# A change to a kernel

A Trainium2 kernel in Tile for eight cores. Each change is traced through the code before it is run; then its result is given, and at the end why.

## The inputs

From the reference program:

~~~python
kernel_name = 'mk_xattn_ffn_d1_seqx_r4_57e658'
~~~

The reference program's inputs, by name, type and shape, before any split over the cores:

~~~text
x: bfloat16 [4, 512, 256]
ctx_1024: bfloat16 [4, 1601, 256]
L0_xattn_Wq: bfloat16 [256, 256]
L0_xattn_bq: bfloat16 [256]
L0_xattn_Wk: bfloat16 [256, 256]
L0_xattn_bk: bfloat16 [256]
L0_xattn_Wv: bfloat16 [256, 256]
L0_xattn_bv: bfloat16 [256]
L0_xattn_Wo: bfloat16 [256, 256]
L0_xattn_bo: bfloat16 [256]
L0_ffn_gate_w: bfloat16 [8, 256]
L0_ffn_w_up: bfloat16 [8, 768, 256]
L0_ffn_w_down: bfloat16 [8, 256, 384]
L0_ffn_sg_gate: bfloat16 [384, 256]
L0_ffn_sg_up: bfloat16 [384, 256]
L0_ffn_sg_down: bfloat16 [256, 384]
~~~

## The kernel

This version passes the check below.

~~~python
from concourse import bass, mybir
from concourse.masks import make_identity
F32 = mybir.dt.float32
BF = mybir.dt.bfloat16
I32 = mybir.dt.int32
ACTF = mybir.ActivationFunctionType
ALU = mybir.AluOpType
def input_shard_spec():
    b = ("core_a", "core_b")
    return {"x": (b, None, None), "ctx_1024": (b, None, None)}
def kernel(tc, ins, outs):
    nc = tc.nc
    out = outs[0]
    x_d = ins["x"]
    ctx_d = ins["ctx_1024"]
    import contextlib
    with contextlib.ExitStack() as st:
        cst = st.enter_context(tc.sbuf_pool(name="cst", bufs=1))
        wk = st.enter_context(tc.sbuf_pool(name="wk", bufs=2))
        hp = st.enter_context(tc.sbuf_pool(name="hp", bufs=3))
        po = st.enter_context(tc.psum_pool(name="po", bufs=1))
        pa = contextlib.ExitStack()
        ps = pa.enter_context(tc.psum_pool(name="ps", bufs=3))
        ET = mybir.EngineType
        startup = contextlib.ExitStack()
        startup.enter_context(tc.manual_schedule(engines={ET.Pool, ET.PE, ET.DVE, ET.Activation}))
        warm = cst.tile([128, 512], BF, name="warm")
        nc.vector.memset(warm[:], 0.0)
        par_v = nc.vector.snap(nc.vector.partition_id() & 1)
        xa = cst.tile([128, 2, 2, 256], BF, name="xa")
        nc.sync.dma_start(out=xa[:], in_=x_d[0].rearrange("(t p two) d -> p t two d", t=2, p=128, two=2))
        ctxT = cst.tile([128, 2, 512], BF, name="ctxT")
        wnat = {}
        def load_w(n, eng):
            t = cst.tile([128, 2, 256], BF, name="nat" + n)
            eng.dma_start(out=t[:], in_=ins["L0_xattn_" + n].rearrange("(c p) d -> p c d", p=128))
            wnat[n] = t
        load_w("Wk", nc.sync)
        load_w("Wq", nc.sync)
        load_w("Wv", nc.sync)
        nc.sync.dma_start_transpose(out=ctxT[:], in_=ctx_d[0, 0:512, :])
        bqkv = cst.tile([128, 3, 2], BF, name="bqkv")
        bo_bc = cst.tile([128, 256], BF, name="bo_bc")
        gate_n = cst.tile([8, 256], BF, name="gate_n")
        WoT = cst.tile([128, 2, 256], BF, name="WoT")
        nc.sync.dma_start_transpose(out=WoT[:], in_=ins["L0_xattn_Wo"][:, :])
        nc.sync.dma_start(out=bo_bc[:], in_=ins["L0_xattn_bo"][None, :].to_broadcast([128, 256]))
        nc.sync.dma_start(out=gate_n[:], in_=ins["L0_ffn_gate_w"][:, :])
        def load_b(i, n):
            nc.gpsimd.dma_start(out=bqkv[:, i, :], in_=ins["L0_xattn_" + n].rearrange("(c p) -> p c", p=128))
        acw = cst.tile([128, 1], F32, name="acw")
        nc.vector.memset(acw[:], 0.0)
        nc.scalar.activation(out=acw[:], in_=acw[:], func=ACTF.Exp)
        hm = cst.tile([128, 8], F32, name="hm")
        nc.gpsimd.memset(hm[:], 1.0)
        nc.gpsimd.affine_select(out=hm[:], in_=hm[:], compare_op=ALU.is_ge, fill=0.0, base=0,
                                pattern=[[-16, 8]], channel_multiplier=1)
        nc.gpsimd.affine_select(out=hm[:], in_=hm[:], compare_op=ALU.is_ge, fill=0.0, base=15,
                                pattern=[[16, 8]], channel_multiplier=-1)
        hmB = cst.tile([128, 8, 128], BF, name="hmB")
        nc.vector.tensor_copy(out=hmB[:], in_=hm[:].unsqueeze(2).to_broadcast([128, 8, 128]))
        ident = cst.tile([128, 128], BF, name="ident")
        make_identity(nc, ident[:])
        mhalf = cst.tile([128, 2], F32, name="mhalf")
        nc.gpsimd.memset(mhalf[:], -0.5)
        load_b(0, "bk")
        load_b(1, "bq")
        M01 = cst.tile([128, 2, 64], BF, name="M01")
        nc.gpsimd.memset(M01[:], 1.0)
        nc.gpsimd.affine_select(out=M01[:], in_=M01[:], compare_op=ALU.is_ge, fill=0.0, base=0,
                                pattern=[[1, 2], [2, 64]], channel_multiplier=-1)
        PT = [cst.tile([128, 16, 256], BF, name="PT0"), cst.tile([128, 16, 512], BF, name="PT1")]
        V1 = cst.tile([128, 4, 16, 17], BF, name="V1")
        nc.vector.memset(V1[:, :, :, 16:17], 1.0)
        wg, wu, wd = [], [], []
        guT = cst.tile([128, 2, 384], BF, name="sgT")
        uuT = cst.tile([128, 2, 384], BF, name="suT")
        ddT = cst.tile([128, 3, 256], BF, name="sdT")
        nc.sync.dma_start_transpose(out=guT[:], in_=ins["L0_ffn_sg_gate"][:, :])
        nc.sync.dma_start_transpose(out=uuT[:], in_=ins["L0_ffn_sg_up"][:, :])
        nc.sync.dma_start_transpose(out=ddT[:], in_=ins["L0_ffn_sg_down"][:, :])
        wg.append(guT[:, :, :]); wu.append(uuT[:, :, :]); wd.append(ddT[:, :, :])
        upv = ins["L0_ffn_w_up"].rearrange("e r d -> (e r) d")
        dnv = ins["L0_ffn_w_down"].rearrange("e r d -> (e r) d")
        for e in range(0, 8, 2):
            upT = cst.tile([128, 2, 1536], BF, name=f"upT{e}")
            dnT = cst.tile([128, 3, 512], BF, name=f"dnT{e}")
            nc.sync.dma_start_transpose(out=upT[:], in_=upv[e * 768:(e + 2) * 768, :])
            nc.sync.dma_start_transpose(out=dnT[:], in_=dnv[e * 256:(e + 2) * 256, :])
            for k in range(2):
                wg.append(upT[:, :, k * 768:k * 768 + 384])
                wu.append(upT[:, :, k * 768 + 384:k * 768 + 768])
                wd.append(dnT[:, :, k * 256:(k + 1) * 256])
        def layernorm(src, dst, tag):
            mv = wk.tile([128, 2], F32, name="mv", tag="mv" + tag)
            st6 = wk.tile([128, 6], F32, name="st", tag="st" + tag)
            nc.vector.bn_stats(out=st6[:], in_=src)
            yield
            nc.vector.bn_aggr(out=mv[:], in_=st6[:])
            ve = wk.tile([128, 1], F32, name="ve", tag="ve" + tag)
            nc.vector.tensor_scalar(out=ve[:], in0=mv[:, 1:2], scalar1=1e-5, scalar2=None, op0=ALU.add)
            rstd = wk.tile([128, 1], F32, name="rstd", tag="rs" + tag)
            nc.gpsimd.tensor_tensor(out=rstd[:], in0=ve[:], in1=mhalf[:, 0:1], op=ALU.pow)
            yield
            nc.vector.tensor_scalar(out=dst, in0=src, scalar1=mv[:, 0:1], scalar2=rstd[:],
                                    op0=ALU.subtract, op1=ALU.mult)
            yield
        pw = ps.tile([128, 512], F32, name="pw", tag="s")
        def fill(n):
            for _ in range(n):
                nc.tensor.matmul(pw[:], warm[:, 0:128], warm[:], start=True, stop=True)
        WT = {"Wo": WoT}
        def wtrans(n, eng):
            p = ps.tile([128, 2, 256], BF, name="ptr", tag="s")
            for c in range(2):
                for o in range(2):
                    nc.tensor.transpose(p[:, c, o * 128:(o + 1) * 128], wnat[n][:, o, c * 128:(c + 1) * 128], ident[:])
            t = cst.tile([128, 2, 256], BF, name="T" + n)
            if eng is nc.scalar:
                nc.scalar.copy(out=t[:], in_=p[:])
            else:
                nc.vector.tensor_copy(out=t[:], in_=p[:])
            WT[n] = t
        KT = cst.tile([128, 2, 512], BF, name="KT")
        QTs = cst.tile([128, 2, 2, 128], BF, name="QTs")
        QTm = cst.tile([128, 2, 2, 8, 128], BF, name="QTm")
        b32 = cst.tile([128, 2, 2], F32, name="b32")
        def kproj(o):
            p = ps.tile([128, 512], F32, name="pk", tag="s")
            for c in range(2):
                nc.tensor.matmul(p[:], WT["Wk"][:, c, o * 128:(o + 1) * 128], ctxT[:, c, :], start=c == 0, stop=c == 1)
            nc.scalar.activation(out=KT[:, o, :], in_=p[:], func=ACTF.Identity, bias=b32[:, 0, o:o + 1])
        v_t = {}
        def vevac(kt2, eng):
            (eng.copy if eng is nc.scalar else eng.tensor_copy)(
                out=V1[:, 2 * kt2:2 * kt2 + 2, :, 0:16], in_=v_t[kt2][:].rearrange("p k (h d) -> p k h d", h=16))
        def vproj(kt2):
            p = (po if kt2 else ps).tile([128, 2, 256], F32, name="pv", tag="m" if kt2 else "s")
            for k in range(2):
                kt = kt2 * 2 + k
                for c in range(2):
                    nc.tensor.matmul(p[:, k, :], ctxT[:, c, kt * 128:(kt + 1) * 128], WT["Wv"][:, c, :], start=c == 0, stop=c == 1)
            v_t[kt2] = p
        xn = cst.tile([128, 2, 256], BF, name="xn")
        xnT = cst.tile([128, 2, 2, 128], BF, name="xnT")
        xsel = [xa[:, t, bass.ds(par_v, 1), :][:, 0, :] for t in range(2)]
        pq = [None, None]
        def xtrans(t):
            p = (po if t else ps).tile([128, 2, 128], BF, name="pxt", tag="m" if t else "s")
            for c in range(2):
                nc.tensor.transpose(p[:, c, :], xn[:, t, c * 128:(c + 1) * 128], ident[:])
            nc.vector.tensor_copy(out=xnT[:, t, :, :], in_=p[:])
        def qproj(t):
            pq[t] = (po if t else ps).tile([128, 2, 128], F32, name="pq", tag="m" if t else "s")
            for o in range(2):
                for c in range(2):
                    nc.tensor.matmul(pq[t][:, o, :], WT["Wq"][:, c, o * 128:(o + 1) * 128], xnT[:, t, c, :], start=c == 0, stop=c == 1)
        def qs(t, o):
            nc.vector.tensor_scalar(out=QTs[:, t, o, :], in0=pq[t][:, o, :], scalar1=b32[:, 1, o:o + 1], scalar2=0.25,
                                    op0=ALU.add, op1=ALU.mult)
        def qm(t, o, m0):
            nc.vector.tensor_tensor(out=QTm[:, t, o, m0:m0 + 4, :], in0=QTs[:, t, o, None, :].to_broadcast([128, 4, 128]),
                                    in1=hmB[:, m0:m0 + 4, :], op=ALU.mult)
        fill(4)
        pw = ps.tile([128, 512], F32, name="pw2", tag="s")
        fill(2)
        ln0 = layernorm(xsel[0], xn[:, 0, :], "a0")
        ln1 = layernorm(xsel[1], xn[:, 1, :], "a1")
        next(ln0)
        next(ln0)
        load_b(2, "bv")
        wtrans("Wk", nc.vector)
        wtrans("Wq", nc.scalar)
        next(ln0)
        next(ln1)
        wtrans("Wv", nc.scalar)
        xtrans(0)
        next(ln1)
        nc.vector.tensor_copy(out=b32[:], in_=bqkv[:, 0:2, :])
        kproj(0)
        qproj(0)
        qs(0, 0)
        qs(0, 1)
        qm(0, 0, 0)
        kproj(1)
        nc.gpsimd.memset(PT[0][:, :, 0:64], 0.0)
        par_p = nc.gpsimd.snap(nc.gpsimd.partition_id() & 1)
        bvT = cst.tile([128, 2, 128], BF, name="bvT")
        nc.gpsimd.tensor_copy(out=bvT[:], in_=bqkv[:, 2, :].unsqueeze(2).to_broadcast([128, 2, 128]))
        nc.gpsimd.memset(PT[1][:, :, 0:64], 0.0)
        xb = cst.tile([128, 2, 256], F32, name="xb")
        for t in range(2):
            nc.gpsimd.tensor_tensor(out=xb[:, t, :], in0=xa[:, t, bass.ds(par_p, 1), :][:, 0, :], in1=bo_bc[:], op=ALU.add)
        o_ps = [None, None]
        s_t = {}
        def korder(t):
            return [1, 0] if t == 0 else [3, 2, 0, 1]
        def heads(t, i):
            return slice(4 * i, 4 * i + 4) if t == 0 else slice(2 * i, 2 * i + 2)
        def scores(t, i):
            s = ps.tile([128, 2, 512], F32, name="s", tag="s")
            s_t[t, i] = s
            for n, kt in enumerate(korder(t)):
                lo = 64 if n == 0 else 0
                c0, c1 = max(0, 128 * n - 64), 128 * n + 64
                for g in range(2):
                    h = (4 * i + 2 * g) if t == 0 else 2 * i + g
                    c, m = h // 8, h % 8
                    lhs = KT[:, c, kt * 128:(kt + 1) * 128]
                    if t == 0:
                        nc.tensor.matmul(s[:, g, 0:384].rearrange("p (h q) -> p h q", h=2)[:, :, c0:c1], lhs,
                                         QTm[:, 0, c, m:m + 2, lo:128], start=True, stop=True)
                    else:
                        nc.tensor.matmul(s[:, g, c0:c1], lhs, QTm[:, 1, c, m, lo:128], start=True, stop=True)
        def soft(t, i):
            s = s_t.pop((t, i))
            P = PT[t][:, heads(t, i), :]
            if t == 0:
                nc.scalar.activation(out=P[:, :, 64:256].rearrange("p (g h) q -> p g h q", g=2),
                                     in_=s[:, :, 0:384].rearrange("p g (h q) -> p g h q", h=2), func=ACTF.Exp)
            else:
                nc.scalar.activation(out=P[:, :, 64:512], in_=s[:, :, 0:448], func=ACTF.Exp)
            D = P[:, :, 64:192].rearrange("p h (b q) -> p h b q", b=2)
            (nc.gpsimd if t else nc.vector).tensor_tensor(out=D, in0=D, in1=M[:, None, None, :].to_broadcast([128, 4 - 2 * t, 2, 64]),
                                                          op=ALU.mult)
        def pv(t, i):
            ko = korder(t)
            for h in range(16)[heads(t, i)]:
                for n, kt in enumerate(ko):
                    nc.tensor.matmul(o_ps[t][:, h, :], PT[t][:, h, 128 * n:128 * n + 128], V1[:, kt, h, :],
                                     start=n == 0, stop=n == len(ko) - 1)
        x1 = [cst.tile([128, 256], F32, name=f"x1_{t}") for t in range(2)]
        xT = [cst.tile([128, 2, 128], BF, name=f"xT{t}") for t in range(2)]
        xh = [cst.tile([128, 2, 128], BF, name=f"xh{t}") for t in range(2)]
        xs = [cst.tile([128, 2, 8, 128], BF, name=f"xs{t}") for t in range(2)]
        gT = cst.tile([128, 2, 8], BF, name="gT")
        def gate_trans():
            p = po.tile([128, 2, 8], BF, name="pg", tag="m")
            for c in range(2):
                nc.tensor.transpose(p[:, c, :], gate_n[:, c * 128:(c + 1) * 128], ident[0:8, 0:8])
            nc.vector.tensor_scalar(out=gT[:], in0=p[:], scalar1=-1.0, scalar2=None, op0=ALU.mult)
        safe = cst.tile([128, 2], BF, name="safe")
        def post(t, On=None):
            if On is None:
                o = o_ps[t]
                r = wk.tile([128, 16], F32, name="r", tag=f"r{t}")
                nc.vector.reciprocal(out=r[:], in_=o[:, :, 16])
                yield "r"
                On = wk.tile([128, 16, 16], BF, name="On", tag=f"On{t}")
                nc.vector.tensor_tensor(out=On[:], in0=o[:, :, 0:16], in1=r[:].unsqueeze(2).to_broadcast([128, 16, 16]), op=ALU.mult)
                ge = wk.tile([128, 16], F32, name="ge", tag=f"ge{t}")
                nc.vector.tensor_scalar(out=ge[:], in0=r[:], scalar1=1e-25, scalar2=None, op0=ALU.is_ge)
                nc.vector.scalar_tensor_tensor(out=ge[:], in0=r[:], scalar=1e25, in1=ge[:], op0=ALU.is_le, op1=ALU.mult,
                                               accum_out=safe[:, t:t + 1])
                yield "On"
            p = po.tile([128, 2, 128], BF, name="pOT", tag="m")
            Of = On[:].rearrange("p h d -> p (h d)")
            for c in range(2):
                nc.tensor.transpose(p[:, c, :], Of[:, c * 128:(c + 1) * 128], ident[:])
            OT = wk.tile([128, 2, 128], BF, name="OT", tag=f"OT{t}")
            nc.vector.tensor_copy(out=OT[:], in_=p[:])
            yield "OT"
            p = po.tile([128, 256], F32, name="pwo", tag="m")
            for c in range(2):
                nc.tensor.matmul(p[:], bvT[:, c, :], WT["Wo"][:, c, :], start=c == 0, stop=False)
            for c in range(2):
                nc.tensor.matmul(p[:], OT[:, c, :], WT["Wo"][:, c, :], start=False, stop=c == 1)
            nc.vector.tensor_tensor(out=x1[t][:], in0=p[:], in1=xb[:, t, :], op=ALU.add)
            yield "x1"
            x2 = wk.tile([128, 256], BF, name="x2", tag=f"x2_{t}")
            ln = layernorm(x1[t][:], x2[:], f"b{t}")
            next(ln)
            yield "bn"
            next(ln)
            yield "aggr"
            next(ln)
            yield "x2"
            p = po.tile([128, 2, 128], BF, name="px2", tag="m")
            for c in range(2):
                nc.tensor.transpose(p[:, c, :], x2[:, c * 128:(c + 1) * 128], ident[:])
            nc.vector.tensor_copy(out=xT[t][:], in_=p[:])
            yield "xT"
            nc.vector.tensor_scalar(out=xh[t][:], in0=xT[t][:], scalar1=0.5, scalar2=None, op0=ALU.mult)
            yield "xh"
            p = po.tile([128, 8], F32, name="plg", tag="m")
            for c in range(2):
                nc.tensor.matmul(p[:], xT[t][:, c, :], gT[:, c, :], start=c == 0, stop=c == 1)
            mx = wk.tile([128, 8], F32, name="mx", tag=f"mx{t}")
            nc.vector.max(out=mx[:], in_=p[:])
            ex = wk.tile([128, 8], F32, name="ex", tag=f"ex{t}")
            nc.scalar.activation(out=ex[:], in_=p[:], func=ACTF.Exp, bias=mx[:, 7:8], scale=-1.0)
            yield "max"
            em = wk.tile([128, 8], F32, name="em", tag=f"em{t}")
            sm = wk.tile([128, 1], F32, name="sm", tag=f"sm{t}")
            nc.vector.scalar_tensor_tensor(out=em[:], in0=p[:], scalar=mx[:, 6:7], in1=ex[:], op0=ALU.is_le, op1=ALU.mult,
                                           accum_out=sm[:])
            rs = wk.tile([128, 1], F32, name="rsm", tag=f"rsm{t}")
            nc.vector.reciprocal(out=rs[:], in_=sm[:])
            yield "em"
            comb = wk.tile([128, 8], F32, name="comb", tag=f"cb{t}")
            nc.vector.tensor_scalar(out=comb[:], in0=em[:], scalar1=rs[:], scalar2=0.5, op0=ALU.mult, op1=ALU.mult)
            yield "comb"
            D = wk.tile([128, 8, 128], BF, name="D", tag=f"D{t}")
            for q in range(2):
                for e in range(4 * q, 4 * q + 4):
                    nc.vector.tensor_scalar(out=D[:, e, :], in0=ident[:], scalar1=comb[:, e:e + 1], scalar2=None, op0=ALU.mult)
                yield "D"
                for c in range(2):
                    p = pf.tile([128, 512], F32, name="pxs", tag="gu")
                    nc.tensor.matmul(p[:], x2[:, c * 128:(c + 1) * 128],
                                     D[:, 4 * q:4 * q + 4, :].rearrange("p e q -> p (e q)"), start=True, stop=True)
                    ov = xs[t][:, c, 4 * q:4 * q + 4, :].rearrange("p e q -> p (e q)")
                    if c == 1 or t == 0:
                        nc.vector.tensor_copy(out=ov, in_=p[:])
                    else:
                        nc.scalar.copy(out=ov, in_=p[:])
                yield "xs"
        y_all = cst.tile([128, 2, 256], BF, name="y_all")
        every = cst.tile([128, 2, 8, 256], BF, name="every")
        y_ps = [None, None]
        h_t = {}
        g_t = {}
        def gu(t, e):
            ss = [pf.tile([128, 512], F32, name="ff", tag="gu") for b in range(2)]
            for b, (w, rhs) in enumerate(((wg[e], xT[t][:]), (wu[e], xh[t][:] if e == 0 else xs[t][:, :, e - 1, :]))):
                for h in range(3):
                    for c in range(2):
                        nc.tensor.matmul(ss[b][:, h * 128:(h + 1) * 128], w[:, c, h * 128:(h + 1) * 128], rhs[:, c, :],
                                         start=c == 0, stop=c == 1)
            th = hp.tile([128, 384], BF, name="th", tag="th")
            nc.scalar.activation(out=th[:], in_=ss[0][:, 0:384], func=ACTF.Tanh, scale=0.5)
            ub = hp.tile([128, 384], BF, name="ub", tag="ub")
            nc.scalar.copy(out=ub[:], in_=ss[1][:, 0:384])
            g_t[t, e] = ss[0], th, ub
        def glu1(t, e):
            g, th, ub = g_t.pop((t, e))
            a = hp.tile([128, 384], BF, name="a", tag="a")
            nc.vector.scalar_tensor_tensor(out=a[:], in0=th[:], scalar=1.0, in1=g[:, 0:384], op0=ALU.add, op1=ALU.mult)
            g_t[t, e] = a, ub
        def glu2(t, e):
            a, ub = g_t.pop((t, e))
            hh = hp.tile([128, 384], BF, name="hh", tag="hh")
            nc.vector.tensor_tensor(out=hh[:], in0=a[:], in1=ub[:], op=ALU.mult)
            h_t[t, e] = hh
        def down(t, e):
            if e == 0:
                y_ps[t] = po.tile([128, 256], F32, name="y", tag="oy")
            hh = h_t.pop((t, e))
            for h in range(3):
                nc.tensor.matmul(y_ps[t][:], hh[:, h * 128:(h + 1) * 128], wd[e][:, h, :],
                                 start=e == 0 and h == 0, stop=e == 8 and h == 2)
            if e == 8:
                nc.vector.tensor_tensor(out=y_all[:, t, :], in0=y_ps[t][:], in1=x1[t][:], op=ALU.add)
        ones = cst.tile([128, 2], BF, name="ones")
        nc.gpsimd.memset(ones[:], 1.0)
        def count_safe():
            p = po.tile([1, 2], F32, name="pcnt", tag="m")
            nc.tensor.matmul(p[:], ones[:, 0:1], safe[:], start=True, stop=True)
            n_safe = cst.tile([1, 1], I32, name="n_safe")
            with nc.allow_low_precision("counts"):
                nc.vector.reduce_sum(out=n_safe[:], in_=p[:], axis=mybir.AxisListType.X)
            return n_safe
        def exact_attention(t):
            nk = 256 * (t + 1)
            am = cst.tile([128, 2, 512], F32, name="am")
            nc.gpsimd.memset(am[:], 0.0)
            nc.gpsimd.affine_select(out=am[:], in_=am[:], compare_op=ALU.is_ge, fill=-3e38, base=256 * t,
                                    pattern=[[1, 2], [-1, 512]], channel_multiplier=2)
            On = wk.tile([128, 16, 16], BF, name="On", tag=f"On{t}")
            for h in range(16):
                c, m = h // 8, h % 8
                p = pf.tile([128, 512], F32, name="es", tag="gu")
                nc.tensor.matmul(p[:, 0:nk], QTm[:, t, c, m, :], KT[:, c, 0:nk], start=True, stop=True)
                sm = wk.tile([128, 512], F32, name="sm_", tag="esm")
                nc.vector.tensor_tensor(out=sm[:, 0:nk], in0=p[:, 0:nk], in1=am[:, bass.ds(par_v, 1), 0:nk][:, 0, :], op=ALU.add)
                mx = wk.tile([128, 2], F32, name="emx", tag="emx")
                nc.vector.reduce_max(out=mx[:, 0:1], in_=sm[:, 0:nk], axis=mybir.AxisListType.X)
                nc.vector.tensor_scalar(out=mx[:, 1:2], in0=mx[:, 0:1], scalar1=-1.0, scalar2=None, op0=ALU.mult)
                P = wk.tile([128, 512], BF, name="eP", tag="eP")
                rs = wk.tile([128, 2], F32, name="ers", tag="ers")
                nc.scalar.activation(out=P[:, 0:nk], in_=sm[:, 0:nk], func=ACTF.Exp, bias=mx[:, 1:2], accum_out=rs[:, 0:1])
                p = pf.tile([128, 512], BF, name="ept", tag="gu")
                for kt in range(nk // 128):
                    nc.tensor.transpose(p[:, kt * 128:(kt + 1) * 128], P[:, kt * 128:(kt + 1) * 128], ident[:])
                eT = wk.tile([128, 512], BF, name="eT", tag="eT")
                nc.vector.tensor_copy(out=eT[:, 0:nk], in_=p[:, 0:nk])
                p = pf.tile([128, 16], F32, name="eo", tag="gu")
                for kt in range(nk // 128):
                    nc.tensor.matmul(p[:], eT[:, kt * 128:(kt + 1) * 128], V1[:, kt, h, 0:16], start=kt == 0, stop=kt == nk // 128 - 1)
                nc.vector.reciprocal(out=rs[:, 1:2], in_=rs[:, 0:1])
                nc.vector.tensor_scalar(out=On[:, h, :], in0=p[:], scalar1=rs[:, 1:2], scalar2=None, op0=ALU.mult)
            return On
        def fallback(n_ok):
            with tc.If(n_ok < 4096, preferred_fallthrough_block=False):
                for t in range(2):
                    for _ in post(t, exact_attention(t)):
                        pass
                    for e in range(9):
                        gu(t, e)
                        glu1(t, e)
                        glu2(t, e)
                        down(t, e)
        def step(g):
            if g is not None:
                next(g, None)
        steps = [(0, i) for i in range(4)] + [(1, i) for i in range(8)]
        N = len(steps)
        posts = [None, None]
        def upto(g, *names):
            for name in names:
                while next(g) != name:
                    pass
        def upto(g, *names):
            for name in names:
                while next(g) != name:
                    pass
        scores(0, 0)
        next(ln1)
        qm(0, 0, 4)
        scores(0, 1)
        vproj(0)
        qm(0, 1, 0)
        xtrans(1)
        scores(0, 2)
        M = cst.tile([128, 64], BF, name="M")
        nc.vector.tensor_copy(out=M[:], in_=M01[:, bass.ds(par_v, 1), :])
        units = [(t, e) for t in range(2) for e in range(9)]
        o_ps[0] = po.tile([128, 16, 17], F32, name="o0", tag="oy")
        for n, (t, i) in enumerate(steps):
            early, late = {4: (None, "On"), 5: ("OT", "x1"), 6: ("bn", "aggr"), 7: ("x2", "xT"), 8: ("xh", "max"),
                           9: ("comb", "D"), 10: ("xs", "D"), 11: ("xs", None)}.get(n, (None, None))
            if n < N - 3:
                soft(t, i)
            if n == 0:
                qm(0, 1, 4)
                qproj(1)
                vevac(0, nc.scalar)
                scores(*steps[3])
                qs(1, 0)
                qs(1, 1)
                qm(1, 0, 0)
            elif n + 3 < N:
                if early:
                    upto(posts[0], early)
                scores(*steps[n + 3])
            elif early:
                upto(posts[0], early)
            if n == 1:
                qm(1, 0, 4)
                vproj(1)
            if n == 2:
                gate_trans()
            if n == 4:
                vevac(1, nc.scalar)
            if n in (3, 4):
                qm(1, 1, 4 * (n - 3))
            if n == N - 4:
                for k in range(N - 3, N):
                    soft(*steps[k])
                pa.close()
                pf = st.enter_context(tc.psum_pool(name="pf", bufs=6, reuse_waits="tile"))
            if n == N - 3:
                gu(*units[0])
            k = n - 1 if n < 5 else n - 2
            if k >= 0 and n != 5:
                if steps[k] == (1, 0):
                    o_ps[1] = po.tile([128, 16, 17], F32, name="o1", tag="oy")
                pv(*steps[k])
            if n == 4:
                posts[0] = post(0)
            if late:
                upto(posts[0], late)
        glu1(*units[0])
        pv(*steps[N - 2])
        gu(*units[1])
        pv(*steps[N - 1])
        posts[1] = post(1)
        upto(posts[1], "On")
        glu1(*units[1])
        glu2(*units[0])
        plan = (("OT", "x1"), ("bn", "aggr"), ("x2", None), ("xT", "xh"), ("max", None), ("em", "comb"), ("D", None), ("xs", "D"), ("xs", None))
        U = len(units)
        for n in range(U):
            A, B = plan[n] if n < len(plan) else (None, None)
            if n + 2 < U:
                gu(*units[n + 2])
                glu1(*units[n + 2])
            if A:
                upto(posts[1], A)
            down(*units[n])
            if n + 1 < U:
                glu2(*units[n + 1])
            if B:
                upto(posts[1], B)
            if n == 5:
                n_safe = count_safe()
            if n == U - 3:
                n_ok = nc.values_load(n_safe[0:1, 0:1], engines=[ET.PE, ET.DVE, ET.Activation, ET.Pool], min_val=0, max_val=4096)
        fallback(n_ok)
        st.enter_context(startup)
        with tc.collective(replica_groups=[list(range(8))], shared_outs=[every[:]], sems=1) as cc:
            (recv,) = cc.sems
            inc = cc.remote_dma_broadcast_einops(every[:], y_all[:], remote_sem=recv, repeat="R p t f -> S p t R f")
            cc.wait_inc(recv, inc, acquire=[every[:]])
        for t, eng in enumerate((nc.sync, nc.scalar)):
            eng.dma_start(out=out[:, 256 * t:256 * t + 256, :].rearrange("b (p two) d -> p b (two d)", two=2),
                          in_=every[:, t, :, :].rearrange("p (b two) d -> p b (two d)", two=2))
~~~

## The check

Each version is built for the chip and then run in the instruction-level simulator with its race detector on. The run must end, and the outputs must be finite and agree with the reference within bounds. A version can fail by a data race, a semaphore race, a deadlock, NaN or inf, wrong values, a read of memory that it has not written, or a refusal by the build. The simulator fills memory that was never written with NaN and refuses most reads of bytes that still belong to an earlier tile. Tile gives a tile its slot at its first write; tiles of one tag take their slots in the order in which the code first writes them, while other ready work may be reordered; a deadlock over slots is found when the kernel is built. The race detector takes semaphore waits and drains, with what follows from them, as order. Queue order serves between TensorE's matmuls and transposes, except in the row-tile case below; on another engine it does not order a compute instruction's write after an earlier compute instruction's read, whatever the distance. It also counts as data races, when nothing orders them, two engines on one PSUM bank and 32-partition quadrant, reads included; two matmuls from different row tiles of one tiling mode into one bank and quadrant; and two Pool instructions in which different Q7 cores both read or both write the same 16 partitions, the cores being counted from each operand's start partition. A wait on an engine's compute instruction covers its earlier compute instructions. Most reads of SBUF or PSUM bytes last written under another tensor's name are refused, padding included.

## Change 1, to the kernel above

~~~diff
--- before.py
+++ after.py
@@ -135,7 +135,7 @@
             (eng.copy if eng is nc.scalar else eng.tensor_copy)(
                 out=V1[:, 2 * kt2:2 * kt2 + 2, :, 0:16], in_=v_t[kt2][:].rearrange("p k (h d) -> p k h d", h=16))
         def vproj(kt2):
-            p = (po if kt2 else ps).tile([128, 2, 256], F32, name="pv", tag="m" if kt2 else "s")
+            p = po.tile([128, 2, 256], F32, name="pv", tag="m")
             for k in range(2):
                 kt = kt2 * 2 + k
                 for c in range(2):
@@ -146,20 +146,20 @@
         xsel = [xa[:, t, bass.ds(par_v, 1), :][:, 0, :] for t in range(2)]
         pq = [None, None]
         def xtrans(t):
-            p = (po if t else ps).tile([128, 2, 128], BF, name="pxt", tag="m" if t else "s")
+            p = (po if t else ps).tile([128, 2, 128], BF, name="pxt", tag="oy" if t else "s")
             for c in range(2):
                 nc.tensor.transpose(p[:, c, :], xn[:, t, c * 128:(c + 1) * 128], ident[:])
             nc.vector.tensor_copy(out=xnT[:, t, :, :], in_=p[:])
         def qproj(t):
-            pq[t] = (po if t else ps).tile([128, 2, 128], F32, name="pq", tag="m" if t else "s")
+            pq[t] = (po if t else ps).tile([128, 2, 128], F32, name="pq", tag="oy" if t else "s")
             for o in range(2):
                 for c in range(2):
                     nc.tensor.matmul(pq[t][:, o, :], WT["Wq"][:, c, o * 128:(o + 1) * 128], xnT[:, t, c, :], start=c == 0, stop=c == 1)
         def qs(t, o):
             nc.vector.tensor_scalar(out=QTs[:, t, o, :], in0=pq[t][:, o, :], scalar1=b32[:, 1, o:o + 1], scalar2=0.25,
                                     op0=ALU.add, op1=ALU.mult)
-        def qm(t, o, m0):
-            nc.vector.tensor_tensor(out=QTm[:, t, o, m0:m0 + 4, :], in0=QTs[:, t, o, None, :].to_broadcast([128, 4, 128]),
+        def qm(t, o, m0, eng=nc.vector):
+            eng.tensor_tensor(out=QTm[:, t, o, m0:m0 + 4, :], in0=QTs[:, t, o, None, :].to_broadcast([128, 4, 128]),
                                     in1=hmB[:, m0:m0 + 4, :], op=ALU.mult)
         fill(4)
         pw = ps.tile([128, 512], F32, name="pw2", tag="s")
@@ -180,8 +180,8 @@
         kproj(0)
         qproj(0)
         qs(0, 0)
+        qm(0, 0, 0)
         qs(0, 1)
-        qm(0, 0, 0)
         kproj(1)
         nc.gpsimd.memset(PT[0][:, :, 0:64], 0.0)
         par_p = nc.gpsimd.snap(nc.gpsimd.partition_id() & 1)
@@ -220,8 +220,10 @@
                                      in_=s[:, :, 0:384].rearrange("p g (h q) -> p g h q", h=2), func=ACTF.Exp)
             else:
                 nc.scalar.activation(out=P[:, :, 64:512], in_=s[:, :, 0:448], func=ACTF.Exp)
+        def mask(t, i):
+            P = PT[t][:, heads(t, i), :]
             D = P[:, :, 64:192].rearrange("p h (b q) -> p h b q", b=2)
-            (nc.gpsimd if t else nc.vector).tensor_tensor(out=D, in0=D, in1=M[:, None, None, :].to_broadcast([128, 4 - 2 * t, 2, 64]),
+            nc.vector.tensor_tensor(out=D, in0=D, in1=M[:, None, None, :].to_broadcast([128, 4 - 2 * t, 2, 64]),
                                                           op=ALU.mult)
         def pv(t, i):
             ko = korder(t)
@@ -231,14 +233,14 @@
                                      start=n == 0, stop=n == len(ko) - 1)
         x1 = [cst.tile([128, 256], F32, name=f"x1_{t}") for t in range(2)]
         xT = [cst.tile([128, 2, 128], BF, name=f"xT{t}") for t in range(2)]
-        xh = [cst.tile([128, 2, 128], BF, name=f"xh{t}") for t in range(2)]
-        xs = [cst.tile([128, 2, 8, 128], BF, name=f"xs{t}") for t in range(2)]
+        yacc = [cst.tile([128, 256], F32, name=f"yacc{t}") for t in range(2)]
+        comb = [cst.tile([128, 8], F32, name=f"comb{t}") for t in range(2)]
         gT = cst.tile([128, 2, 8], BF, name="gT")
         def gate_trans():
             p = po.tile([128, 2, 8], BF, name="pg", tag="m")
             for c in range(2):
                 nc.tensor.transpose(p[:, c, :], gate_n[:, c * 128:(c + 1) * 128], ident[0:8, 0:8])
-            nc.vector.tensor_scalar(out=gT[:], in0=p[:], scalar1=-1.0, scalar2=None, op0=ALU.mult)
+            nc.vector.tensor_copy(out=gT[:], in_=p[:])
         safe = cst.tile([128, 2], BF, name="safe")
         def post(t, On=None):
             if On is None:
@@ -280,77 +282,61 @@
                 nc.tensor.transpose(p[:, c, :], x2[:, c * 128:(c + 1) * 128], ident[:])
             nc.vector.tensor_copy(out=xT[t][:], in_=p[:])
             yield "xT"
-            nc.vector.tensor_scalar(out=xh[t][:], in0=xT[t][:], scalar1=0.5, scalar2=None, op0=ALU.mult)
-            yield "xh"
             p = po.tile([128, 8], F32, name="plg", tag="m")
             for c in range(2):
                 nc.tensor.matmul(p[:], xT[t][:, c, :], gT[:, c, :], start=c == 0, stop=c == 1)
+            yield "lg"
             mx = wk.tile([128, 8], F32, name="mx", tag=f"mx{t}")
             nc.vector.max(out=mx[:], in_=p[:])
-            ex = wk.tile([128, 8], F32, name="ex", tag=f"ex{t}")
-            nc.scalar.activation(out=ex[:], in_=p[:], func=ACTF.Exp, bias=mx[:, 7:8], scale=-1.0)
+            hb = wk.tile([128, 1], F32, name="hb", tag=f"hb{t}")
+            nc.vector.tensor_scalar(out=hb[:], in0=mx[:, 0:1], scalar1=mx[:, 1:2], scalar2=-0.5, op0=ALU.add, op1=ALU.mult)
+            top = wk.tile([128, 8], F32, name="top", tag=f"top{t}")
+            nc.vector.tensor_scalar(out=top[:], in0=p[:], scalar1=mx[:, 1:2], scalar2=0.5, op0=ALU.is_ge, op1=ALU.mult)
             yield "max"
-            em = wk.tile([128, 8], F32, name="em", tag=f"em{t}")
-            sm = wk.tile([128, 1], F32, name="sm", tag=f"sm{t}")
-            nc.vector.scalar_tensor_tensor(out=em[:], in0=p[:], scalar=mx[:, 6:7], in1=ex[:], op0=ALU.is_le, op1=ALU.mult,
-                                           accum_out=sm[:])
-            rs = wk.tile([128, 1], F32, name="rsm", tag=f"rsm{t}")
-            nc.vector.reciprocal(out=rs[:], in_=sm[:])
-            yield "em"
-            comb = wk.tile([128, 8], F32, name="comb", tag=f"cb{t}")
-            nc.vector.tensor_scalar(out=comb[:], in0=em[:], scalar1=rs[:], scalar2=0.5, op0=ALU.mult, op1=ALU.mult)
+            th = wk.tile([128, 8], F32, name="gth", tag=f"gth{t}")
+            nc.scalar.activation(out=th[:], in_=p[:], func=ACTF.Tanh, bias=hb[:])
+            nc.vector.scalar_tensor_tensor(out=comb[t][:], in0=th[:], scalar=1.0, in1=top[:], op0=ALU.add, op1=ALU.mult)
             yield "comb"
-            D = wk.tile([128, 8, 128], BF, name="D", tag=f"D{t}")
-            for q in range(2):
-                for e in range(4 * q, 4 * q + 4):
-                    nc.vector.tensor_scalar(out=D[:, e, :], in0=ident[:], scalar1=comb[:, e:e + 1], scalar2=None, op0=ALU.mult)
-                yield "D"
-                for c in range(2):
-                    p = pf.tile([128, 512], F32, name="pxs", tag="gu")
-                    nc.tensor.matmul(p[:], x2[:, c * 128:(c + 1) * 128],
-                                     D[:, 4 * q:4 * q + 4, :].rearrange("p e q -> p (e q)"), start=True, stop=True)
-                    ov = xs[t][:, c, 4 * q:4 * q + 4, :].rearrange("p e q -> p (e q)")
-                    if c == 1 or t == 0:
-                        nc.vector.tensor_copy(out=ov, in_=p[:])
-                    else:
-                        nc.scalar.copy(out=ov, in_=p[:])
-                yield "xs"
         y_all = cst.tile([128, 2, 256], BF, name="y_all")
         every = cst.tile([128, 2, 8, 256], BF, name="every")
-        y_ps = [None, None]
+        y_ps = {}
         h_t = {}
         g_t = {}
         def gu(t, e):
-            ss = [pf.tile([128, 512], F32, name="ff", tag="gu") for b in range(2)]
-            for b, (w, rhs) in enumerate(((wg[e], xT[t][:]), (wu[e], xh[t][:] if e == 0 else xs[t][:, :, e - 1, :]))):
+            ss = [pf.tile([128, 512], F32, name="ff", tag="gu", bufs=5) for b in range(2)]
+            for b, w in enumerate((wg[e], wu[e])):
                 for h in range(3):
                     for c in range(2):
-                        nc.tensor.matmul(ss[b][:, h * 128:(h + 1) * 128], w[:, c, h * 128:(h + 1) * 128], rhs[:, c, :],
+                        nc.tensor.matmul(ss[b][:, h * 128:(h + 1) * 128], w[:, c, h * 128:(h + 1) * 128], xT[t][:, c, :],
                                          start=c == 0, stop=c == 1)
+            g_t[t, e] = ss
+        def silu(t, e):
+            g, u = g_t[t, e]
+            sg = hp.tile([128, 384], BF, name="sg", tag="sg")
+            nc.scalar.activation(out=sg[:], in_=g[:, 0:384], func=ACTF.Silu)
+            g_t[t, e] = sg, u
+        def silu2(t, e):
+            g, u = g_t[t, e]
             th = hp.tile([128, 384], BF, name="th", tag="th")
-            nc.scalar.activation(out=th[:], in_=ss[0][:, 0:384], func=ACTF.Tanh, scale=0.5)
-            ub = hp.tile([128, 384], BF, name="ub", tag="ub")
-            nc.scalar.copy(out=ub[:], in_=ss[1][:, 0:384])
-            g_t[t, e] = ss[0], th, ub
-        def glu1(t, e):
-            g, th, ub = g_t.pop((t, e))
-            a = hp.tile([128, 384], BF, name="a", tag="a")
-            nc.vector.scalar_tensor_tensor(out=a[:], in0=th[:], scalar=1.0, in1=g[:, 0:384], op0=ALU.add, op1=ALU.mult)
-            g_t[t, e] = a, ub
-        def glu2(t, e):
-            a, ub = g_t.pop((t, e))
+            nc.scalar.activation(out=th[:], in_=g[:, 0:384], func=ACTF.Tanh, scale=0.5)
+            sg = hp.tile([128, 384], BF, name="sg", tag="sg")
+            nc.vector.scalar_tensor_tensor(out=sg[:], in0=th[:], scalar=1.0, in1=g[:, 0:384], op0=ALU.add, op1=ALU.mult)
+            g_t[t, e] = sg, u
+        def glu(t, e):
+            sg, u = g_t.pop((t, e))
             hh = hp.tile([128, 384], BF, name="hh", tag="hh")
-            nc.vector.tensor_tensor(out=hh[:], in0=a[:], in1=ub[:], op=ALU.mult)
+            nc.vector.tensor_tensor(out=hh[:], in0=u[:, 0:384], in1=sg[:], op=ALU.mult)
             h_t[t, e] = hh
         def down(t, e):
-            if e == 0:
-                y_ps[t] = po.tile([128, 256], F32, name="y", tag="oy")
+            y = pf.tile([128, 256], F32, name="y", tag="y") if e % 2 == 0 or (t, e) == (0, 1) else po.tile([128, 256], F32, name="y", tag="oy")
             hh = h_t.pop((t, e))
             for h in range(3):
-                nc.tensor.matmul(y_ps[t][:], hh[:, h * 128:(h + 1) * 128], wd[e][:, h, :],
-                                 start=e == 0 and h == 0, stop=e == 8 and h == 2)
-            if e == 8:
-                nc.vector.tensor_tensor(out=y_all[:, t, :], in0=y_ps[t][:], in1=x1[t][:], op=ALU.add)
+                nc.tensor.matmul(y[:], hh[:, h * 128:(h + 1) * 128], wd[e][:, h, :], start=h == 0, stop=h == 2)
+            y_ps[t, e] = y
+        def accum(t, e, s0=1.0):
+            sc = s0 if e == 0 else comb[t][:, e - 1:e]
+            nc.vector.scalar_tensor_tensor(out=yacc[t][:] if e < 8 else y_all[:, t, :], in0=y_ps.pop((t, e))[:], scalar=sc,
+                                           in1=x1[t][:] if e == 0 else yacc[t][:], op0=ALU.mult, op1=ALU.add)
         ones = cst.tile([128, 2], BF, name="ones")
         nc.gpsimd.memset(ones[:], 1.0)
         def count_safe():
@@ -369,7 +355,7 @@
             On = wk.tile([128, 16, 16], BF, name="On", tag=f"On{t}")
             for h in range(16):
                 c, m = h // 8, h % 8
-                p = pf.tile([128, 512], F32, name="es", tag="gu")
+                p = pf.tile([128, 512], F32, name="es", tag="gu", bufs=5)
                 nc.tensor.matmul(p[:, 0:nk], QTm[:, t, c, m, :], KT[:, c, 0:nk], start=True, stop=True)
                 sm = wk.tile([128, 512], F32, name="sm_", tag="esm")
                 nc.vector.tensor_tensor(out=sm[:, 0:nk], in0=p[:, 0:nk], in1=am[:, bass.ds(par_v, 1), 0:nk][:, 0, :], op=ALU.add)
@@ -379,12 +365,12 @@
                 P = wk.tile([128, 512], BF, name="eP", tag="eP")
                 rs = wk.tile([128, 2], F32, name="ers", tag="ers")
                 nc.scalar.activation(out=P[:, 0:nk], in_=sm[:, 0:nk], func=ACTF.Exp, bias=mx[:, 1:2], accum_out=rs[:, 0:1])
-                p = pf.tile([128, 512], BF, name="ept", tag="gu")
+                p = pf.tile([128, 512], BF, name="ept", tag="gu", bufs=5)
                 for kt in range(nk // 128):
                     nc.tensor.transpose(p[:, kt * 128:(kt + 1) * 128], P[:, kt * 128:(kt + 1) * 128], ident[:])
                 eT = wk.tile([128, 512], BF, name="eT", tag="eT")
                 nc.vector.tensor_copy(out=eT[:, 0:nk], in_=p[:, 0:nk])
-                p = pf.tile([128, 16], F32, name="eo", tag="gu")
+                p = pf.tile([128, 16], F32, name="eo", tag="gu", bufs=5)
                 for kt in range(nk // 128):
                     nc.tensor.matmul(p[:], eT[:, kt * 128:(kt + 1) * 128], V1[:, kt, h, 0:16], start=kt == 0, stop=kt == nk // 128 - 1)
                 nc.vector.reciprocal(out=rs[:, 1:2], in_=rs[:, 0:1])
@@ -397,102 +383,87 @@
                         pass
                     for e in range(9):
                         gu(t, e)
-                        glu1(t, e)
-                        glu2(t, e)
+                        silu(t, e)
+                        glu(t, e)
                         down(t, e)
-        def step(g):
-            if g is not None:
-                next(g, None)
-        steps = [(0, i) for i in range(4)] + [(1, i) for i in range(8)]
-        N = len(steps)
-        posts = [None, None]
+                        accum(t, e)
         def upto(g, *names):
             for name in names:
                 while next(g) != name:
                     pass
-        def upto(g, *names):
-            for name in names:
-                while next(g) != name:
-                    pass
+        steps = [(0, i) for i in range(4)] + [(1, i) for i in range(8)]
+        N = len(steps)
+        units = [(t, e) for t in range(2) for e in range(9)]
+        U = len(units)
+        M = cst.tile([128, 64], BF, name="M")
         scores(0, 0)
         next(ln1)
         qm(0, 0, 4)
+        xtrans(1)
         scores(0, 1)
+        qm(0, 1, 0)
+        qproj(1)
+        nc.vector.tensor_copy(out=M[:], in_=M01[:, bass.ds(par_v, 1), :])
+        scores(0, 2)
         vproj(0)
-        qm(0, 1, 0)
-        xtrans(1)
-        scores(0, 2)
-        M = cst.tile([128, 64], BF, name="M")
-        nc.vector.tensor_copy(out=M[:], in_=M01[:, bass.ds(par_v, 1), :])
-        units = [(t, e) for t in range(2) for e in range(9)]
-        o_ps[0] = po.tile([128, 16, 17], F32, name="o0", tag="oy")
+        posts = [None, None]
         for n, (t, i) in enumerate(steps):
-            early, late = {4: (None, "On"), 5: ("OT", "x1"), 6: ("bn", "aggr"), 7: ("x2", "xT"), 8: ("xh", "max"),
-                           9: ("comb", "D"), 10: ("xs", "D"), 11: ("xs", None)}.get(n, (None, None))
-            if n < N - 3:
+            if n < 9:
                 soft(t, i)
+            mask(t, i)
             if n == 0:
                 qm(0, 1, 4)
-                qproj(1)
-                vevac(0, nc.scalar)
-                scores(*steps[3])
                 qs(1, 0)
                 qs(1, 1)
-                qm(1, 0, 0)
-            elif n + 3 < N:
-                if early:
-                    upto(posts[0], early)
+                for m0 in (0, 4):
+                    qm(1, 1, m0, nc.gpsimd)
+            if n in (1, 2):
+                qm(1, 0, 4 * (n - 1))
+            if n + 3 < N:
                 scores(*steps[n + 3])
-            elif early:
-                upto(posts[0], early)
             if n == 1:
-                qm(1, 0, 4)
+                vevac(0, nc.scalar)
                 vproj(1)
-            if n == 2:
+                o_ps[0] = po.tile([128, 16, 17], F32, name="o0", tag="oy")
+            if n == 3:
+                vevac(1, nc.scalar)
                 gate_trans()
+            if n == 10:
+                gu(*units[0])
+                silu2(*units[0])
+                glu(*units[0])
+            if n >= 1:
+                if steps[n - 1] == (1, 0):
+                    o_ps[1] = po.tile([128, 16, 17], F32, name="o1", tag="oy")
+                pv(*steps[n - 1])
             if n == 4:
-                vevac(1, nc.scalar)
-            if n in (3, 4):
-                qm(1, 1, 4 * (n - 3))
-            if n == N - 4:
-                for k in range(N - 3, N):
+                posts[0] = post(0)
+            piece = {4: "On", 5: "OT", 6: "bn", 7: "aggr", 8: "x2", 9: "xT", 10: "lg", 11: "comb"}.get(n)
+            if piece:
+                upto(posts[0], piece)
+            if n == 8:
+                for k in range(9, N):
                     soft(*steps[k])
                 pa.close()
-                pf = st.enter_context(tc.psum_pool(name="pf", bufs=6, reuse_waits="tile"))
-            if n == N - 3:
-                gu(*units[0])
-            k = n - 1 if n < 5 else n - 2
-            if k >= 0 and n != 5:
-                if steps[k] == (1, 0):
-                    o_ps[1] = po.tile([128, 16, 17], F32, name="o1", tag="oy")
-                pv(*steps[k])
-            if n == 4:
-                posts[0] = post(0)
-            if late:
-                upto(posts[0], late)
-        glu1(*units[0])
-        pv(*steps[N - 2])
+                pf = st.enter_context(tc.psum_pool(name="pf", bufs=1, reuse_waits="tile"))
         gu(*units[1])
+        silu(*units[1])
         pv(*steps[N - 1])
+        glu(*units[1])
         posts[1] = post(1)
         upto(posts[1], "On")
-        glu1(*units[1])
-        glu2(*units[0])
-        plan = (("OT", "x1"), ("bn", "aggr"), ("x2", None), ("xT", "xh"), ("max", None), ("em", "comb"), ("D", None), ("xs", "D"), ("xs", None))
-        U = len(units)
+        plan = ("OT", "x1", "bn", "aggr", "x2", "xT", "lg", "comb")
         for n in range(U):
-            A, B = plan[n] if n < len(plan) else (None, None)
             if n + 2 < U:
                 gu(*units[n + 2])
-                glu1(*units[n + 2])
-            if A:
-                upto(posts[1], A)
+                silu(*units[n + 2])
             down(*units[n])
-            if n + 1 < U:
-                glu2(*units[n + 1])
-            if B:
-                upto(posts[1], B)
-            if n == 5:
+            if n + 2 < U:
+                glu(*units[n + 2])
+            accum(*units[n], 0.5 if n == 0 else 1.0)
+            if n < len(plan):
+                upto(posts[1], plan[n])
+            if n == len(plan):
                 n_safe = count_safe()
             if n == U - 3:
                 n_ok = nc.values_load(n_safe[0:1, 0:1], engines=[ET.PE, ET.DVE, ET.Activation, ET.Pool], min_val=0, max_val=4096)
~~~

### Trace

1. Hunks in order.
 - `vproj`: always tag `m` in `po`.
 - `xtrans(1)`, `qproj(1)`: tag `oy` instead of `m`.
 - `qm`: takes an engine.
 - `qm(0, 0, 0)`: moves before `qs(0, 1)`.
 - `soft`: split, the masking now in `mask`, on VectorE only.
 - `xh`, `xs`: removed; `yacc` and `comb` become `cst` tiles.
 - `gT`: loses its sign flip.
 - Router: tanh form, reading `plg` in `m`.
 - `gu`: both halves read `xT`; `silu`, `silu2`, `glu` replace `glu1`, `glu2`.
 - `down`: a fresh `y` per expert; `accum` is added.
 - `pf`: `bufs=1`, with `bufs=5` on `gu`.
 - Fallback, main loop and tail: reordered; `count_safe` moves to n=8.

2. PSUM banks. `po` has tags `m` and `oy`, one slot each; the largest tile is 16*17*4 = 1088 bytes, so 2 banks. `ps` has three slots of 2*512*4 = 4096 bytes, so 6 banks. Total 8. After `pa.close()`, `pf` has `gu` 5 and `y` 1, again 6. Space holds.

3. Tag `m` early. `vproj(0)` writes it before the loop. `vevac(0, nc.scalar)` reads it at n=1, and `vproj(1)` follows in the same trip. `vevac(1)` comes at n=3 just before `gate_trans()`. Could TensorE block on a release that stands behind it? At n=1 ScalarE runs `soft(0,1)` and then `vevac(0)`; both need only TensorE work already issued. No cycle. The first `pv` is at n=1 after `vevac(0)` and uses key tiles 1 and 0. Key tiles 2 and 3 are first used at n=5, after `vevac(1)`.

4. Tag `oy`. `xtrans(1)` is read by its copy into `xnT`; `qproj(1)` then takes the slot and reads that copy. At n=0 `qs(1, 0)` and `qs(1, 1)` read `pq[1]`. `o0` is first written by `pv` at n=1, after them. `o0` is read in `post` up to `On` at n=4; `o1` is written at n=5. `o1` is read by `upto(posts[1], "On")` before the tail loop, whose first `oy` use is `down(0,3)`. Each release is issued before the next tenant.

5. Query masks. Do the scores find `QTm` written? `scores(0,0)` needs c=0, m 0..3, from `qm(0,0,0)`. `scores(0,1)` needs m 4..7, from `qm(0,0,4)`. `scores(0,2)` has `qm(0,1,0)` earlier; `scores(0,3)` at n=0 follows `qm(0,1,4)`. `scores(1,0)` at n=1 follows `qm(1,0,0)`; `scores(1,2)` at n=3 follows the n=2 call. `scores(1,4)` at n=5 reads the c=1 data written by Pool at n=0. That Pool multiply touches only SBUF, starts at partition 0 on every operand, and its `QTs` comes from `qs(1,1)` issued before. Tile supplies the cross-engine waits. Complete.

6. Mask against exp and `pv`. `mask(t, i)` runs for n=0..11. For n=9, 10, 11 the exp was issued at n=8. `pv(*steps[n - 1])` follows its mask by one trip, and `pv(*steps[N - 1])` stands after the loop. `M` is written before the loop. `scores(11)` at n=8 takes the slot freed by `soft` of step 8, issued earlier that trip. All twelve steps are covered once.

7. Pool hand-over. `pf` opens after `soft` 9, 10 and 11 are queued, so every `ps` tile has its last reader in the stream. `gu(units[0])` at n=10 needs `xT[0]`; the piece at n=9 is `"xT"`. The ScalarE tanh then waits on TensorE work already issued. No cycle.

8. `gu` slots. Unit 0 holds 1 and 2, unit 1 holds 3 and 4, unit 2 takes 5 and 1. Slot 1 is freed by the VectorE read in `silu2`, slot 2 by `glu(0)`, both issued at n=10. Unit 3 takes 2 and 3; slot 3's `silu(1)` precedes. In a middle trip, n=7, `glu` of unit 8 precedes the next `gu`. For `hh` with three buffers, at n=0 units 0, 1 and 2 are present; unit 3's write comes after `down(0)` has read. For `y` in one slot, `down(0,1)` follows `accum(0,0)`. Closed.

9. Late x-data. `gu(units[9])`, that is (1,0), is issued at n=7; `xT[1]` comes from plan index 5. `accum(1,1)` is at n=10 and `comb[1]` at index 7. `comb[0]` is finished at loop n=11. No reader precedes its writer.

10. Router arithmetic. With top logits m0 and m1, softmax over the pair gives sigmoid(2l − m0 − m1) = 0.5(1 + tanh(l − (m0+m1)/2)). `hb` is −0.5(m0+m1), `top` is 0.5 where l ≥ m1, and `comb` is (tanh+1)*top. This matches, with the logits now positive through the plain `gT` copy. The former extra 0.5 paid for (tanh+1)*g = 2·silu; true `Silu` needs none.

11. Unit 0 is the exception: `silu2` gives 2·silu, and `0.5 if n == 0` repairs it. Does the fallback inherit 0.5? It uses `silu` and `accum(t, e)` with s0=1.0. `accum` starts from `x1`, carries `yacc` through e=7, and writes `y_all` at e=8. Multiplying after the down product is linear, so equal.

12. Bank sharing in the router. ScalarE tanh reads `plg` while VectorE's `top` reads it too, and `hb` alone would release tanh. The Trainium skill's PSUM page counts two engines' reads of one bank and quadrant as a collision. Does something order them? Both access one tile, and Tile serializes any same-bank pair of two engines within a tensor, so tanh waits on `top`. The same covers ScalarE and VectorE on `ss[0]` in `silu2`, which are already data-dependent through `th`.

13. Operand legality. `glu` reads `u` from PSUM with `sg` in SBUF; `silu2` and `accum` likewise take one PSUM tensor each, within the PSUM page's limit. Only columns 0:384 of `gu` tiles are read, all written by matmul. `Silu` is listed among the activation functions on the Trainium skill's ScalarE page.

14. `count_safe` at n=8 takes `m` after `comb[1]` closed at n=7; `values_load` at n=15 follows. `safe` has both columns by `On`. The removed `x2`-times-`D` matmuls leave no consumer behind.

15. No fault is found. The riskiest new access is the tanh read of `plg` beside `top`, closed by Tile's same-bank ordering; next comes the five-slot rotation, closed by the order of `silu` and `glu` before each later `gu`. The forecast is a pass.

Verdict before the run: it passes the check (chance of passing: 84 in 100).

### Result

The version passed the check.

## Why change 1 passed

A near version deadlocked:

~~~text
concourse.bass_interp.DeadlockException: Deadlock detected!
Core 0, ins I-517, BassTilePoolBoundary (release boundary of pool ps) from kernel.py::441 deadlocked waiting for instruction I-568, InstActivation from kernel.py::222 to complete in instruction I-517
Core 0, ins I-517, BassTilePoolBoundary (release boundary of pool ps) from kernel.py::441 deadlocked waiting for instruction I-2371, BassTileRelease from test.py::544 to start in instruction I-517
Core 0, ins I-518, BassTilePoolBoundary (alloc boundary of pool pf) from kernel.py::442 deadlocked waiting for instruction I-517, BassTilePoolBoundary (release boundary of pool ps) from kernel.py::441 to start in instruction I-518
[cut]
~~~

From that version to this one:

~~~diff
--- before.py
+++ after.py
@@ -221,4 +221,6 @@
             else:
                 nc.scalar.activation(out=P[:, :, 64:512], in_=s[:, :, 0:448], func=ACTF.Exp)
+        def mask(t, i):
+            P = PT[t][:, heads(t, i), :]
             D = P[:, :, 64:192].rearrange("p h (b q) -> p h b q", b=2)
             nc.vector.tensor_tensor(out=D, in0=D, in1=M[:, None, None, :].to_broadcast([128, 4 - 2 * t, 2, 64]),
@@ -407,5 +409,7 @@
         posts = [None, None]
         for n, (t, i) in enumerate(steps):
-            soft(t, i)
+            if n < 9:
+                soft(t, i)
+            mask(t, i)
             if n == 0:
                 qm(0, 1, 4)
@@ -414,8 +418,8 @@
                 for m0 in (0, 4):
                     qm(1, 1, m0, nc.gpsimd)
+            if n in (1, 2):
+                qm(1, 0, 4 * (n - 1))
             if n + 3 < N:
                 scores(*steps[n + 3])
-            if n in (1, 2):
-                qm(1, 0, 4 * (n - 1))
             if n == 1:
                 vevac(0, nc.scalar)
@@ -439,4 +443,6 @@
                 upto(posts[0], piece)
             if n == 8:
+                for k in range(9, N):
+                    soft(*steps[k])
                 pa.close()
                 pf = st.enter_context(tc.psum_pool(name="pf", bufs=1, reuse_waits="tile"))
~~~

It could most easily have broken where the scores pool hands its six PSUM banks to `pf`. At n=8, `for k in range(9, N): soft(*steps[k])` puts the exps of steps 9, 10 and 11 in the stream before `pa.close()`. They need only score matmuls issued by n=8, so `ps` can be released and `pf` opened.

The near version called `soft(t, i)` in each trip, so those three exps, the last readers of `ps` tiles, came after the close. Its message has the release boundary of `ps` waiting for I-568, an InstActivation at the line of the t=1 exp, and the `pf` alloc boundary waiting for that release. Which of the three I-568 is, and what held it, the message does not say. Likely chain: ScalarE is under `manual_schedule`, and at n=10 `silu2` stands before the exp of step 11 and needs a `pf` tile. Moving the multiply by `M` into `mask` lets the exps go early while masking stays in its trip.

The rule, from the message: a pool's release waits for the readers of its tiles, those placed after the close included.

The near version also issued `scores(1, 0)` at n=1 before `qm(1, 0, 0)`, a read of `QTm` ahead of its write. That fault alone was not run; here the `qm` call stands first.

On a chip. No chip run of this version is shown, and a pass in the simulator leaves that open.

The trace in hindsight. Step 7 decided it: the exps of steps 9 to 11 are queued before `pf` opens. Step 6 checks that the masks still cover all twelve steps, and step 5 checks the `qm` order that the near version had wrong.

Step 2 is false in "the largest tile is 16*17*4 = 1088 bytes": `vproj` now always puts `[128, 2, 256]` F32 in tag `m`, 2*256*4 = 2048 bytes. That still fits one bank, so 2 + 6 = 8 stands.

The pass settles, at the build, the slot rotation of step 8 and, in the simulator, the same-bank reads of step 12 and the router values of step 10. No step rested on a left-out line.

To carry over. When a PSUM pool is closed inside a software-pipelined loop to make room for another, list every reader of its tiles and check that each is issued before the close, and not behind an instruction that needs the new pool.
